# A change to a kernel

A Trainium2 kernel in raw Bass. Each change is traced through the code before it is run; then its result is given, and at the end why.

## The inputs

From the reference program:

~~~python
kernel_name = 'mk_recurrent_d1_jaxref_r8_b58ba0'
_drawn_inputs = setup_inputs
def setup_inputs(seed: int=0):
    np.random.seed(seed)
    _w = jnp.asarray
    def _L0_attn_setup():
        import jax, jax.numpy as jnp
        import numpy as np
        EMBED_DIM = 256
        NUM_HEADS = 32
        HEAD_DIM = EMBED_DIM // NUM_HEADS
        BATCH = 2
        SEQ_LEN = 256
        key = jax.random.key(seed)
        ks = jax.random.split(key, 5)
        scale = 1.0 / np.sqrt(EMBED_DIM)
        x = jax.random.normal(ks[0], (BATCH, SEQ_LEN, EMBED_DIM), dtype=jnp.float32)
        Wq = jax.random.normal(ks[1], (EMBED_DIM, EMBED_DIM), dtype=jnp.float32) * scale
        Wk = jax.random.normal(ks[2], (EMBED_DIM, EMBED_DIM), dtype=jnp.float32) * scale
        Wv = jax.random.normal(ks[3], (EMBED_DIM, EMBED_DIM), dtype=jnp.float32) * scale
        Wo = jax.random.normal(ks[4], (EMBED_DIM, EMBED_DIM), dtype=jnp.float32) * scale
        return {'x': x, 'Wq': Wq, 'Wk': Wk, 'Wv': Wv, 'Wo': Wo}
    _L0_attn_in = _L0_attn_setup()
    def _L0_ffn_setup():
        import jax, jax.numpy as jnp
        import numpy as np
        N_GROUP = 8
        TOPK_GROUP = 3
        TOP_K = 6
        ROUTED_SCALE = 1.0
        key = jax.random.key(seed)
        ks = jax.random.split(key, 8)
        B, S, H, I, E = (2, 256, 256, 128, 32)
        SI = 2 * I
        s = 0.02
        return {'hidden_states': jax.random.normal(ks[0], (B, S, H), jnp.float32), 'gate_weight': jax.random.normal(ks[1], (E, H), jnp.float32) * s, 'w1': jax.random.normal(ks[2], (E, I, H), jnp.float32) * s, 'w2': jax.random.normal(ks[3], (E, H, I), jnp.float32) * s, 'w3': jax.random.normal(ks[4], (E, I, H), jnp.float32) * s, 'sw1': jax.random.normal(ks[5], (SI, H), jnp.float32) * s, 'sw2': jax.random.normal(ks[6], (H, SI), jnp.float32) * s, 'sw3': jax.random.normal(ks[7], (SI, H), jnp.float32) * s}
    _L0_ffn_in = _L0_ffn_setup()
    _d = {'L0_attn_x': _L0_attn_in['x'], 'L0_attn_Wq': _L0_attn_in['Wq'], 'L0_attn_Wk': _L0_attn_in['Wk'], 'L0_attn_Wv': _L0_attn_in['Wv'], 'L0_attn_Wo': _L0_attn_in['Wo'], 'L0_ffn_gate_weight': _L0_ffn_in['gate_weight'], 'L0_ffn_w1': _L0_ffn_in['w1'], 'L0_ffn_w2': _L0_ffn_in['w2'], 'L0_ffn_w3': _L0_ffn_in['w3'], 'L0_ffn_sw1': _L0_ffn_in['sw1'], 'L0_ffn_sw2': _L0_ffn_in['sw2'], 'L0_ffn_sw3': _L0_ffn_in['sw3']}
    _x0 = _d['L0_attn_x']
    _d['L0_attn_x'] = jax.random.normal(jax.random.fold_in(jax.random.key(seed), 1), (8, 512, 256), dtype=_x0.dtype)
    del _x0
    return _d
def setup_inputs(seed=0):
    import zlib
    import numpy as np
    out = dict(_drawn_inputs(seed))
    spreads = {}
    factors = {'L0_attn_Wq': 7.196,
     'L0_attn_Wk': 7.267,
     'L0_attn_Wv': 7.167,
     'L0_attn_Wo': 7.189,
     'L0_ffn_gate_weight': 8.0,
     'L0_ffn_w1': 8.0,
     'L0_ffn_w2': 8.0,
     'L0_ffn_w3': 8.0,
     'L0_ffn_sw1': 7.606,
     'L0_ffn_sw2': 7.551,
     'L0_ffn_sw3': 7.53}
    for name, (base, spread) in spreads.items():
        noise = np.random.default_rng([zlib.crc32(name.encode()), seed]).standard_normal(out[name].shape)
        drawn = base * np.exp(spread * noise) if base else spread * noise
        out[name] = jnp.asarray(drawn.astype(out[name].dtype))
    for name, factor in factors.items():
        out[name] = (out[name] * factor).astype(out[name].dtype)
    return out
~~~

## The kernel

This version passes the check below. Parts that the changes do not touch are left out, as marked.

~~~python
from contextlib import ExitStack
import numpy as np
import concourse.bass as bass
from concourse import mybir
ALU = mybir.AluOpType
# ... lines 6 to 12 stand in the diff
B, S, H = 8, 512, 256
T = B * S
TILES = T // P
TB = S // P
HC = H // P
E, I, SI = 32, 128, 256
GROUPS, TOP_GROUPS, TOP_K = 8, 3, 6
PER_GROUP = E // GROUPS
HEAD_DIM = 8
SCALE = 1.0 / float(np.sqrt(HEAD_DIM))
EPS = 1e-5
XN_RING = 3
# ... lines 25 to 83 stand in the diff
            return ctx.enter_context(nc.sbuf_tensor(name, shape, dt))
        def sem(name):
            return ctx.enter_context(nc.semaphore(name))
        def sems(name, n):
            return [sem(f"{name}{i}") for i in range(n)]
        slots_d = nc.dram_tensor("slots_d", [SLOTS, H], F32).ap()
        ysh_d = nc.dram_tensor("ysh_d", [T, H], F32).ap()
        table_d = nc.dram_tensor("table_d", [2 * P], I32).ap()
        x_b, ysh_b = (a.rearrange("(b t p) c -> b p t c", t=TB, p=P) for a in (x, ysh_d))
        x_t, ysh_t, out_t = (a.rearrange("(t p) c -> t p c", p=P) for a in (x, ysh_d, out))
        w_all = sb("w_all", [P, E * WEXP])
        s_all = sb("s_all", [P, TILES * H])
        places = {"at": 0}
        early = sb("early", [P, 9632])
# ... lines 98 to 102 left out
            return v.rearrange("p (c n) -> p c n", c=c)
# ... lines 104 to 114 stand in the diff
        tri = sb("tri", [P, P], BF16)
        ones = sb("ones", [P, P], BF16)
        work = sb("work", [P, 9 * 512 + 2 * 1024])
        def part(at, n, c=None):
            return chunks(work[:, at:at + n], c) if c else work[:, at:at + n]
        g_s, a_s, p_s, r_s, m_s = (part(512 * k, 512, HC) for k in range(5))
        silu_s = [part(2560 + 512 * k, 512) for k in range(2)]
        hT_s = part(3584, 1024, HC)
        y_s = [part(4608 + 1024 * k, 1024, TB) for k in range(2)]
# ... lines 124 to 148 stand in the diff
        expd = shifted
        cnt_et, inc_et, pos, wts = gt, eq, pref, scores
        by_rank = carve(BATCH_ROWS * E)
# ... lines 152 to 156 left out
        row1, row2, row3 = (sb(n, [P, TB]) for n in ("row1", "row2", "row3"))
        slot_at = sb("slot_at", [P, GATHERS], I32)
        wk = sb("wk", [P, GATHERS])
        first = sb("first", [P, E])
# ... lines 161 to 168 left out
        at = places["at"] - BATCH_ROWS * E - 5 * gfull - 7 * full
# ... lines 170 to 174 left out
        expert, expert_i = sb("expert", [P, 2]), sb("expert_i", [P, 2], I32)
        table = sb("table", [P, 2], I32)
        stats = sb("stats", [P, TB, 6])
        mv = sb("mv", [P, TB, 2])
        var, std, rough, newt, rstd = (sb(n, [P, TB]) for n in ("var", "std", "rough", "newt", "rstd"))
        ps = ctx.enter_context(nc.psum_tensor("ps", [P, 8, 512], F32))
        s_const = sem("s_const")
# ... lines 182 to 190 stand in the diff
        s_var = sem("s_var")
        s_warm = sem("s_warm")
        s_std = sem("s_std")
# ... lines 194 to 203 stand in the diff
        s_shift = sem("s_shift")
        s_exp = sem("s_exp")
        s_sel = sem("s_sel")
# ... lines 207 to 210 left out
        s_table = sem("s_table")
        s_table_d = sem("s_table_d")
        s_tables = sem("s_tables")
        s_pads = sems("s_pads", B)
        s_disp = sems("s_disp", XN_RING)
# ... lines 216 to 218 left out
        s_silu = sem("s_silu")
        s_h = sem("s_h")
# ... lines 221 to 223 left out
        s_at = sem("s_at")
        s_mx = sem("s_mx")
        s_nmx = sem("s_nmx")
# ... lines 227 to 237 stand in the diff
        def turned_half(v, n):
            return v[:, :, 2 * n * P:(2 * n + 2) * P]
        def turned_psum(n):
# ... lines 241 to 253 stand in the diff
        ENG = mybir.EngineType
        @block.sync
# ... lines 256 to 326 stand in the diff
        def _(pool):
            pool.memset(ident[:], 0.0).then_inc(s_const, 1)
# ... lines 329 to 341 left out
            for b in range(B):
# ... lines 343 to 345 left out
                for t in range(TB):
                    for k in range(TOP_K):
                        at = b * BATCH_ROWS + t * TOP_K + k
                        pool.indirect_dma_start(slots_d[:, :], bass.IndirectOffsetOnAxis(ap=slot_at[:, at:at + 1], axis=0),
                                                xn[b % XN_RING][:, t, :], None, bounds_check=SLOTS - 1,
                                                oob_is_err=False).then_inc(s_disp[b % XN_RING], 16)
            stored = 0
# ... lines 353 to 359 stand in the diff
                    if at >= RING:
                        pool.wait_ge(s_acc, at - RING + 1)
                    pool.indirect_dma_start(gath[:, at % RING, :], None, slots_d[:, :],
                                            bass.IndirectOffsetOnAxis(ap=slot_at[:, at:at + 1], axis=0),
                                            bounds_check=SLOTS - 1, oob_is_err=False).then_inc(s_gath[at % RING], 16)
# ... lines 365 to 372 stand in the diff
            def turned(b):
                for n in range(2):
                    act.wait_ge(s_xt_ps, b * 2 + n + 1)
                    act.activation(turned_half(xnT[b % 2], n), turned_psum(n), ACT.Copy).then_inc(s_xt, 1)
            def gate_scores(b):
                act.wait_ge(s_lg_ps, b + 1)
# ... lines 379 to 421 stand in the diff
                        act.wait_ge(s_ysh[b % 2], 16 * (b // 2))
                    act.wait_ge(s_y_ps, b * 2 + n + 1)
                    act.activation(y_s[b % 2][:, 2 * n:2 * n + 2, :],
                                   ps[:, 6 + n, :].rearrange("p (t c) -> p t c", c=H), ACT.Copy).then_inc(s_y, 1)
                    if n == 0:
                        act.wait_ge(s_r_ps, b + 1)
                        act.activation(r_s, chunks(ps[:, 1, :]), ACT.Copy).then_inc(s_r, 1)
# ... lines 429 to 431 left out
                act.activation(m_s, chunks(ps[:, 1, :]), ACT.Copy).then_inc(s_m, 1)
                if not last:
                    gram(b + 1)
                for n in range(2):
                    act.wait_ge(s_at_ps, b * 2 + n + 1)
# ... lines 437 to 488 stand in the diff
            pe.wait_ge(s_gw, 16)
            def turn(b):
                for n in range(2):
                    pe.wait_ge(s_xn, b * TB + 2 * n + 2)
                    if n == 0 and b >= 2:
                        pe.wait_ge(s_at, b * 2 - 2)
# ... lines 495 to 501 left out
            def gate(b):
                if b >= 1:
                    pe.wait_ge(s_h, b * HC - 1)
                for t in range(TB):
                    if t % 2 == 0:
                        pe.wait_ge(s_xt, b * 2 + t // 2 + 1)
                    for c in range(HC):
                        mm = pe.matmul(ps[:, 4, t * E:(t + 1) * E], xnT[b % 2][:, c, t * P:(t + 1) * P],
                                       g_w[:, c, :], start=(c == 0), stop=(c == HC - 1))
                mm.then_inc(s_lg_ps, 1)
            def count(b):
                pe.wait_ge(s_sel, b + 1)
                pe.matmul(ps[:, count_bank(b), 0:full], ones[:], sel16[:], start=True, stop=True)
                pe.matmul(ps[:, count_bank(b), full:2 * full], tri[:], sel16[:], start=True, stop=True).then_inc(s_cnt, 1)
            def product(bank, lhs, rhs, done):
                for m in range(HC):
                    for k in range(HC):
# ... lines 519 to 530 stand in the diff
                    for k in range(HC):
                        at = (2 * n + t) * P
                        mm = pe.matmul(ps[:, bank + n, t * H:(t + 1) * H], lhs[:, k, at:at + P], rhs[:, k, :],
                                       start=(k == 0), stop=(k == HC - 1))
                mm.then_inc(done, 1)
            def gram(b, m):
                for t in range(TB):
                    mm = pe.matmul(ps[:, 0, m * H:(m + 1) * H], xn[b % XN_RING][:, t, m * P:(m + 1) * P],
                                   xn[b % XN_RING][:, t, :], start=(t == 0), stop=(t == TB - 1))
                mm.then_inc(s_g_ps, 1)
            def batch(b):
                last = b == B - 1
# ... lines 543 to 550 stand in the diff
                if b >= 1:
                    pe.wait_ge(s_m, b)
# ... lines 553 to 559 stand in the diff
                product(0, w_q, a_s, s_s_ps)
                if not last:
                    gate(b + 1)
                pe.wait_ge(s_h, b * HC + HC)
# ... lines 564 to 569 left out
                if not last:
                    gram(b + 1, 0)
# ... lines 572 to 580 stand in the diff
            turn(0)
            gate(0)
# ... lines 583 to 639 stand in the diff
            def normal(b):
                base = b * LN_STEPS
                for t in range(TB):
                    dve.bn_stats(stats[:, t, :], rows_of(b)[:, t * H:(t + 1) * H]).then_inc(s_stats, 1)
                dve.wait_ge(s_stats, b * TB + TB)
                for t in range(TB):
# ... lines 646 to 648 left out
                dve.tensor_scalar(var[:], mv[:, :, 1], EPS, None, ALU.add).then_inc(s_var, 1)
# ... lines 650 to 667 left out
            def then(ins):
                links["n"] += 1
                ins.then_inc(s_chain, 1)
                dve.wait_ge(s_chain, links["n"])
# ... lines 672 to 677 left out
            def choose(vals, n, k, above, same, prefix, chosen, again):
# ... lines 679 to 688 left out
                then(dve.tensor_tensor(chosen, above, prefix, ALU.add))
            def route(b):
# ... lines 691 to 700 stand in the diff
                then(dve.tensor_tensor(by(scores, E), by(expd, E), spread(row3[:], E), ALU.mult))
# ... lines 702 to 757 left out
            def weigh(b):
# ... lines 759 to 762 left out
                dve.tensor_tensor(ranked, every_rank(pos), top8[:, :, 0:TOP_K].unsqueeze(3).to_broadcast(
                    [P, TB, TOP_K, E]), ALU.is_equal)
# ... lines 765 to 771 stand in the diff
            def finish_table():
# ... lines 773 to 793 stand in the diff
                dve.wait_ge(s_s_ps, b + 1)
                dve.tensor_reduce(mx[:], chunks(ps[:, 0, :]), AX_X, ALU.max).then_inc(s_mx, 1)
                dve.wait_ge(s_mx, b + 1)
                dve.tensor_scalar(nmx[:], mx[:], -SCALE, None, ALU.mult).then_inc(s_nmx, 1)
# ... lines 798 to 800 left out
# ... lines 801 to 807 stand in the diff
                if b + 2 < B:
                    normal(b + 2)
# ... lines 810 to 816 stand in the diff
            normal(1)
            dve.wait_ge(s_const, 13)
            dve.tensor_copy(tile_row[:], tile_i[:])
            dve.memset(first[:], 0.0)
            for v in (grown, moved):
# ... lines 822 to 830 stand in the diff
            for c in range(2, B):
                dve.wait_ge(s_x[c], 16)
# ... lines 833 to 879 stand in the diff
# ... lines 880 to 902 left out
~~~

## The check

Each version is built for the chip and then run in the instruction-level simulator with its race detector on. The run must end, and the outputs must be finite and agree with the reference within bounds. A version can fail by a data race, a semaphore race, a deadlock, NaN or inf, wrong values, a read of memory that it has not written, or a refusal by the build. The simulator fills memory that was never written with NaN and refuses most reads of bytes that still belong to an earlier tile. The race detector takes semaphore waits and drains, with what follows from them, as order. Queue order serves between TensorE's matmuls and transposes, except in the row-tile case below; on another engine it does not order a compute instruction's write after an earlier compute instruction's read, whatever the distance. It also counts as data races, when nothing orders them, two engines on one PSUM bank and 32-partition quadrant, reads included; two matmuls from different row tiles of one tiling mode into one bank and quadrant; and two Pool instructions in which different Q7 cores both read or both write the same 16 partitions, the cores being counted from each operand's start partition. A wait on an engine's compute instruction covers its earlier compute instructions. Most reads of SBUF or PSUM bytes last written under another tensor's name are refused, padding included.

## Change 1, to the kernel above

~~~diff
--- before.py
+++ after.py
@@ -6,7 +6,6 @@
 ACT = mybir.ActivationFunctionType
 F32 = mybir.dt.float32
 BF16 = mybir.dt.bfloat16
-F16 = mybir.dt.float16
 I32 = mybir.dt.int32
 AX_X = mybir.AxisListType.X
 P = 128
@@ -25,59 +24,23 @@
 BATCH_ROWS = TB * TOP_K
 WEXP = HC * 2 * I + H
 EB = E // B
-HALF = EB // 2
-X_UP, W_UP = 256.0, 64.0
-PARTS = ((0, 0), (0, 1), (1, 0))
 SLOT_TILES = T * TOP_K // P + E
-PAIRS, UNROLL = SLOT_TILES // 2, 6
-RING = 2 * UNROLL
+PAIRS, DEEP = SLOT_TILES // 2, 6
+RING = 2 * DEEP
+HELD = 12
 GATHERS = TILES * TOP_K
 GATHER_PAIRS = GATHERS // 2
-BEHIND = 4 * UNROLL
+BEHIND = 4 * DEEP
 SLOTS = SLOT_TILES * P
-class Item:
-    def __init__(self, round, c):
-        self.round, self.c = round, c
-        self.static = isinstance(round, int)
-        self.n = round * UNROLL + c
-        self.slot = c % UNROLL
-    def rounds(self, each, back=0):
-        return self.round * each + each * ((self.c - back) // UNROLL)
-    def behind(self, k):
-        return not self.static or self.n >= k
 def registers(nc, engine, table, at, n, most):
     return nc.values_load_multi_w_load_instructions(
         table[0:1, bass.ds(at, n)], engines=[engine], min_val=0, max_val=most,
         skip_runtime_bounds_check_because="the tables' entries are bounded where they are computed")[1]
-def staged(eng, stages, numbers=None):
-    first = min(-lead for _, lead, _ in stages) // UNROLL
-    last = -(-max(n - lead for _, lead, n in stages) // UNROLL)
-    def busy(r):
-        return [[0 <= r * UNROLL + c + lead < n for c in range(UNROLL)] for _, lead, n in stages]
-    def even(r):
-        return r >= 1 and all(all(b) or not any(b) for b in busy(r)) and all(
-            r * UNROLL + lead >= (UNROLL if lead > -BEHIND else 2 * UNROLL) for (_, lead, _), b in zip(stages, busy(r)) if any(b))
-    def one(round, r):
-        loaded = numbers(round, r) if numbers else None
-        for c in range(UNROLL):
-            for k, (stage, lead, _) in enumerate(stages):
-                if busy(r)[k][c]:
-                    item = Item(round, c + lead)
-                    if loaded:
-                        item.number = lambda h, at=c + lead: loaded[2 * at + h]
-                    stage(item)
-    r = first
-    while r < last:
-        same = r
-        while even(r) and same < last and even(same) and busy(same) == busy(r):
-            same += 1
-        if same - r >= 2:
-            with eng.Fori(r, same) as k:
-                one(k, r)
-            r = same
-        else:
-            one(r, r)
-            r += 1
+def in_steps(*stages):
+    for s in range(min(-lead for _, lead, _ in stages), max(n - lead for _, lead, n in stages)):
+        for stage, lead, n in stages:
+            if 0 <= s + lead < n:
+                stage(s + lead)
 def gated_attention_moe(nc, x, wq, wk_, wvT, wo, gwT, wexp, sw13T, sw2T, out):
     with ExitStack() as ctx:
         def sb(name, shape, dt=F32):
@@ -104,11 +67,7 @@
         xn = [chunks(carve(TB * H), TB) for _ in range(XN_RING)]
         xnT = [chunks(carve(HC * S)) for _ in range(2)]
         w_q, w_k, w_vT, w_o, sw2 = (chunks(carve(HC * H)) for _ in range(5))
-        raw_at = (2 * TB * H, 2 * HC * S + XN_RING * TB * H + 5 * HC * H)
-        raw_last = [early[:, at:at + HALF * WEXP].rearrange("p (e c) -> p e c", e=HALF) for at in raw_at]
-        sw13_raw = w_all[:, (E - 2) * WEXP:(E - 2) * WEXP + 2 * HC * SI]
-        sw13 = sb("sw13", [P, 2, 2, HC, SI], F16)
-        xnT16 = sb("xnT16", [P, 2, HC, S], F16)
+        sw13 = sb("sw13", [P, 2, HC, SI])
         g_w = sb("g_w", [P, HC, E])
         pad = sb("pad", [P, H])
         ident = sb("ident", [P, P])
@@ -124,25 +83,20 @@
         mx, nmx, rsum, rinv = (sb(n, [P, HC]) for n in ("mx", "nmx", "rsum", "rinv"))
         slot = part(0, RING * H, RING)
         at = RING * H
-        xT = [part(at + 2 * H * k, 2 * H).bitcast(F16).rearrange("p (s h c n) -> p s h c n", s=2, h=2, c=HC)
-              for k in range(2)]
-        at += 4 * H
+        xT = [part(at + 2 * H * k, 2 * H).rearrange("p (h c n) -> p h c n", h=2, c=HC) for k in range(2)]
         silu_e, h_e = ([part(at + (2 * n + k) * 2 * I, 2 * I, 2) for k in range(2)] for n in range(2))
         at += 8 * I
-        hT_e = [part(at + 2 * P * k, 2 * P).bitcast(F16).rearrange("p (s h n) -> p s h n", s=2, h=2) for k in range(2)]
+        hT_e = [part(at + 2 * P * k, 2 * P, 2) for k in range(2)]
         at += 4 * P
         g_l = [part(at + H * k, H) for k in range(2)]
         assert at + 2 * H <= work.shape[1]
         gath = early[:, 0:RING * H].rearrange("p (k c) -> p k c", k=RING)
-        at = raw_at[0] + HALF * WEXP
-        w_off = early[0:1, at:at + SLOT_TILES].bitcast(I32)
-        assert RING * H <= at and at + SLOT_TILES <= XN_RING * TB * H + HC * S
-        at = XN_RING * TB * H + HC * S
-        y_e = early[:, at:at + RING * H].rearrange("p (k c) -> p k c", k=UNROLL)
+        w_off = sb("w_off", [1, 2 * P], I32)
+        at = RING * H
+        y_e = early[:, at:at + RING * H].rearrange("p (k c) -> p k c", k=DEEP)
         at += RING * H
         x_l, ysh_l, o_l = ([early[:, at + (2 * n + k) * H:at + (2 * n + k + 1) * H] for k in range(2)] for n in range(3))
-        assert at + 6 * H <= places["at"] + HALF * WEXP
-        w16 = w_all[:].bitcast(F16)
+        assert at + 6 * H <= places["at"]
         full, gfull = TB * E, TB * GROUPS
         logits, shifted, scores, masked, gt, eq, pref, sel = (carve(full) for _ in range(8))
         gs, ggt, geq, gpref, gsel = (carve(gfull) for _ in range(5))
@@ -182,9 +136,6 @@
         s_w = sem("s_w")
         s_gw = sem("s_gw")
         s_wexp = sem("s_wexp")
-        s_wlast = sem("s_wlast")
-        s_whi = sem("s_whi")
-        s_wlo = sem("s_wlo")
         s_x = sems("s_x", B)
         s_stats = sem("s_stats")
         s_ln = sem("s_ln")
@@ -194,10 +145,7 @@
         s_xn = sem("s_xn")
         s_xt_ps = sem("s_xt_ps")
         s_xt = sem("s_xt")
-        s_xthi = sem("s_xthi")
-        s_xtlo = sem("s_xtlo")
-        s_sw_raw = sem("s_sw_raw")
-        s_swhi, s_swlo = sem("s_swhi"), sem("s_swlo")
+        s_sw13 = sem("s_sw13")
         s_lg_ps = sem("s_lg_ps")
         s_lg = sem("s_lg")
         s_chain = sem("s_chain")
@@ -227,11 +175,10 @@
         s_ex = sem("s_ex")
         s_ri = sem("s_ri")
         s_ysh = sems("s_ysh", 2)
-        s_slot = sems("s_slot", UNROLL)
+        s_slot = sems("s_slot", DEEP)
         s_eT_ps, s_eab_ps, s_ehT_ps, s_ey_ps = (sem(n) for n in ("s_eT_ps", "s_eab_ps", "s_ehT_ps", "s_ey_ps"))
-        s_eThi, s_eT, s_esilu, s_eh = (sem(n) for n in ("s_eThi", "s_eT", "s_esilu", "s_eh"))
-        s_ehThi, s_ehT, s_ey = (sem(n) for n in ("s_ehThi", "s_ehT", "s_ey"))
-        s_store = sems("s_store", UNROLL)
+        s_eT, s_esilu, s_eh, s_ehT, s_ey = (sem(n) for n in ("s_eT", "s_esilu", "s_eh", "s_ehT", "s_ey"))
+        s_store = sems("s_store", DEEP)
         s_gath = sems("s_gath", RING)
         s_xl, s_yshl, s_out = (sems(n, 2) for n in ("s_xl", "s_yshl", "s_out"))
         s_acc, s_gate, s_sg, s_o = (sem(n) for n in ("s_acc", "s_gate", "s_sg", "s_o"))
@@ -241,13 +188,8 @@
             return chunks(ps[:, 2 + n, :])
         def count_bank(b):
             return 2 if b == 0 else 5
-        def weights_of(b, low):
-            return w16[:, b * (EB * 2 * WEXP):(b + 1) * (EB * 2 * WEXP)].rearrange(
-                "p (e c) -> p e c", e=EB)[:, :, low * WEXP:(low + 1) * WEXP]
-        def raw_weights(b):
-            return w_all[:, (b + 1) * (EB * WEXP):(b + 2) * (EB * WEXP)].rearrange("p (e c) -> p e c", e=EB)
         def up(p):
-            return ps[:, 2 + p.slot % 2, :].rearrange("p (h w n) -> p h w n", h=2, w=2)
+            return ps[:, 2 + p % 2, :].rearrange("p (h w n) -> p h w n", h=2, w=2)
         def rows_of(b):
             return s_all[:, b * TB * H:(b + 1) * TB * H]
         block = ctx.enter_context(nc.Block())
@@ -256,71 +198,60 @@
         def _(sp):
             def load_x(b):
                 sp.dma_start(rows_of(b).rearrange("p (t c) -> p t c", c=H), x_b[b]).then_inc(s_x[b], 16)
-            def load_rest():
-                for dst, src in ((w_k, wk_), (w_q, wq), (sw2, sw2T), (w_o, wo), (w_vT, wvT)):
-                    sp.dma_start(dst, src.rearrange("(c p) n -> p c n", p=P)).then_inc(s_w, 16)
-                for b in range(2, B):
-                    load_x(b)
             for b in range(2):
                 load_x(b)
+            for dst, src in ((w_k, wk_), (w_q, wq), (sw2, sw2T), (w_o, wo), (w_vT, wvT)):
+                sp.dma_start(dst, src.rearrange("(c p) n -> p c n", p=P)).then_inc(s_w, 16)
             sp.wait_ge(s_const, 2)
             at = 0
             for b in range(B):
                 to = (b + 1) * BATCH_ROWS + E
+                if b >= 2:
+                    sp.wait_ge(s_sel, b - 1)
+                    load_x(b)
                 sp.dma_start(slots_d[at * P:to * P].rearrange("(n p) c -> p n c", p=P),
                              pad[:].unsqueeze(1).to_broadcast([P, to - at, H])).then_inc(s_pads[b], 16)
                 at = to
-                if b == 0:
-                    load_rest()
             sp.wait_ge(s_table, 1)
-            sp.wait_ge(s_disp[2], 16 * BATCH_ROWS * 2)
-            sp.wait_ge(s_at, 2 * (B - 1))
-            for k in range(2):
-                at = ((B - 1) * EB + k * HALF) * WEXP
-                sp.dma_start(raw_last[k], wexp[:, at:at + HALF * WEXP].rearrange("p (e c) -> p e c", e=HALF)).then_inc(
-                    s_wlast, 16)
             with nc.allow_non_contiguous_dma(reason="a small table"):
                 sp.dma_start(table_d.rearrange("(c p) -> p c", p=P), table[:]).then_inc(s_table_d, 16)
             sp.wait_ge(s_table_d, 16)
-            sp.dma_start(w_off, table_d[0:SLOT_TILES].unsqueeze(0)).then_inc(s_tables, 16)
-            sp.wait_ge(s_tables, 16)
+            sp.dma_start(w_off[:], table_d.unsqueeze(0)).then_inc(s_tables, 16)
             for k, n in enumerate((3, 3, 2)):
                 sp.wait_ge(s_disp[k], 16 * BATCH_ROWS * n)
             sp.wait_ge(s_at, 2 * B)
             for k in range(2):
                 sp.wait_ge(s_ysh[k], 16 * (B // 2))
-            sp.wait_ge(s_wlo, B + 1)
             def rows_of_pair(p):
-                return slots_d[bass.ds(p.n * (2 * P), 2 * P), :].rearrange("(h p) c -> p h c", p=P)
+                return slots_d[p * (2 * P):(p + 1) * (2 * P), :].rearrange("(h p) c -> p h c", p=P)
             def load_slots(p):
-                if p.behind(UNROLL):
-                    sp.wait_ge(s_eT_ps, p.n - UNROLL + 1)
-                sp.dma_start(slot[:, 2 * p.slot:2 * p.slot + 2, :], rows_of_pair(p)).then_inc(s_slot[p.slot], 16)
+                k = p % DEEP
+                if p >= DEEP:
+                    sp.wait_ge(s_eT_ps, p - DEEP + 1)
+                sp.dma_start(slot[:, 2 * k:2 * k + 2, :], rows_of_pair(p)).then_inc(s_slot[k], 16)
             def store_y(p):
-                sp.wait_ge(s_ey, p.n + 1)
-                sp.dma_start(rows_of_pair(p), y_e[:, p.slot, :].rearrange("p (h c) -> p h c", h=2)).then_inc(
-                    s_store[p.slot], 16)
-            def token_tile(q):
-                return q.round * 2 + (q.c // 3), (q.c // 3) % 2
+                sp.wait_ge(s_ey, p + 1)
+                sp.dma_start(rows_of_pair(p), y_e[:, p % DEEP, :].rearrange("p (h c) -> p h c", h=2)).then_inc(
+                    s_store[p % DEEP], 16)
             def load_shared(q):
-                if q.slot % 3 == 2:
-                    t, k = token_tile(q)
-                    if q.behind(2 * 3):
+                if q % 3 == 2:
+                    t = q // 3
+                    if t >= 2:
                         sp.wait_ge(s_acc, t * TOP_K - 2 * TOP_K + 1)
-                    sp.dma_start(ysh_l[k], ysh_t[t] if q.static else ysh_d[bass.ds(t * P, P), :]).then_inc(s_yshl[k], 16)
+                    sp.dma_start(ysh_l[t % 2], ysh_t[t]).then_inc(s_yshl[t % 2], 16)
             def load_x_again(q):
-                if q.slot % 3 == 0:
-                    t, k = token_tile(q)
-                    if q.behind(2 * 3):
+                if q % 3 == 0:
+                    t = q // 3
+                    if t >= 2:
                         sp.wait_ge(s_o, t - 1)
-                    sp.dma_start(x_l[k], x_t[t] if q.static else x[bass.ds(t * P, P), :]).then_inc(s_xl[k], 16)
+                    sp.dma_start(x_l[t % 2], x_t[t]).then_inc(s_xl[t % 2], 16)
             def store_out(q):
-                if q.slot % 3 == 0:
-                    t, k = token_tile(q)
+                if q % 3 == 0:
+                    t = q // 3
                     sp.wait_ge(s_o, t + 1)
-                    sp.dma_start(out_t[t] if q.static else out[bass.ds(t * P, P), :], o_l[k]).then_inc(s_out[k], 16)
-            staged(sp, [(store_y, -2, PAIRS), (load_slots, UNROLL, PAIRS), (load_shared, -BEHIND + UNROLL, GATHER_PAIRS),
-                        (load_x_again, -BEHIND, GATHER_PAIRS), (store_out, -BEHIND - UNROLL, GATHER_PAIRS)])
+                    sp.dma_start(out_t[t], o_l[t % 2]).then_inc(s_out[t % 2], 16)
+            in_steps((store_y, -2, PAIRS), (load_slots, DEEP, PAIRS), (load_shared, -BEHIND + DEEP, GATHER_PAIRS),
+                     (load_x_again, -BEHIND, GATHER_PAIRS), (store_out, -BEHIND - DEEP, GATHER_PAIRS))
             for k in range(2):
                 sp.wait_ge(s_out[k], 16 * (TILES // 2))
         @block.gpsimd
@@ -353,7 +284,7 @@
             for t in range(TILES):
                 complete = min(-(-((t + 1) * TOP_K + E - 1) // 2), PAIRS)
                 for pair in range(stored, complete):
-                    pool.wait_ge(s_store[pair % UNROLL], 16 * (pair // UNROLL + 1))
+                    pool.wait_ge(s_store[pair % DEEP], 16 * (pair // DEEP + 1))
                 stored = complete
                 for k in range(TOP_K):
                     at = t * TOP_K + k
@@ -365,8 +296,7 @@
         @block.scalar
         def _(act):
             act.dma_start(g_w[:], gwT.rearrange("(c p) n -> p c n", p=P)).then_inc(s_gw, 16)
-            act.dma_start(sw13_raw.rearrange("p (w c n) -> p w c n", w=2, c=HC),
-                          sw13T.rearrange("w (c p) n -> p w c n", p=P)).then_inc(s_sw_raw, 16)
+            act.dma_start(sw13[:], sw13T.rearrange("w (c p) n -> p w c n", p=P)).then_inc(s_sw13, 16)
             def root(b):
                 act.wait_ge(s_var, b + 1)
                 act.activation(std[:], var[:], ACT.Sqrt).then_inc(s_std, 1)
@@ -379,43 +309,27 @@
                 if b >= 1:
                     act.wait_ge(s_shift, b)
                 act.activation(logits, ps[:, 4, 0:full], ACT.Copy).then_inc(s_lg, 1)
-                for n in range(2):
-                    act.activation(turned_half(xnT16[:, 0], n), turned_psum(n), ACT.Copy, scale=X_UP).then_inc(s_xthi, 1)
                 act.wait_ge(s_shift, b + 1)
                 act.activation(expd, shifted, ACT.Exp).then_inc(s_exp, 1)
-            def high_weights(b):
-                act.wait_ge(s_wexp, b * 16 + 16)
-                if b >= 1:
-                    act.wait_ge(s_wlo, b)
-                act.activation(weights_of(b, 0), raw_weights(b), ACT.Copy, scale=W_UP).then_inc(s_whi, 1)
-            def high_weights_last():
-                act.wait_ge(s_wlast, 32)
-                act.wait_ge(s_wlo, B - 1)
-                for k in range(2):
-                    act.activation(weights_of(B - 1, 0)[:, k * HALF:(k + 1) * HALF], raw_last[k], ACT.Copy,
-                                   scale=W_UP).then_inc(s_whi, 1)
             def gram(b):
                 act.wait_ge(s_g_ps, b * HC + HC)
                 act.activation(g_s, chunks(ps[:, 0, :]), ACT.Copy).then_inc(s_g, 1)
             def batch(b):
                 last = b == B - 1
-                if not last:
-                    act.dma_start(w_all[:, (b + 1) * (EB * WEXP):(b + 2) * (EB * WEXP)],
-                                  wexp[:, b * (EB * WEXP):(b + 1) * (EB * WEXP)]).then_inc(s_wexp, 16)
+                act.dma_start(w_all[:, b * (EB * WEXP):(b + 1) * (EB * WEXP)],
+                              wexp[:, b * (EB * WEXP):(b + 1) * (EB * WEXP)]).then_inc(s_wexp, 16)
                 act.wait_ge(s_a_ps, b + 1)
                 act.activation(a_s, chunks(ps[:, 1, :]), ACT.Copy).then_inc(s_a, 1)
                 for m in range(HC):
                     act.wait_ge(s_ab_ps, b * HC + m + 1)
-                    act.activation(silu_s[m], ps[:, 4 + 2 * m, :], ACT.Silu, scale=1.0 / (X_UP * W_UP)).then_inc(s_silu, 1)
+                    act.activation(silu_s[m], ps[:, 4 + 2 * m, :], ACT.Silu).then_inc(s_silu, 1)
                 if not last:
                     turned(b + 1)
                 act.wait_ge(s_nmx, b + 1)
                 for c in range(HC):
                     act.activation(p_s[:, c, :], ps[:, 0, c * H:(c + 1) * H], ACT.Exp, bias=nmx[:, c:c + 1],
                                    scale=SCALE, accum_out=rsum[:, c:c + 1]).then_inc(s_ex, 1)
-                if last:
-                    high_weights_last()
-                else:
+                if not last:
                     gate_scores(b + 1)
                 for n in range(2):
                     if n == 0 and b >= 2:
@@ -437,52 +351,39 @@
                     act.activation(rows_of(b)[:, n * 2 * H:(n + 1) * 2 * H], ps[:, 2 + n, :], ACT.Copy).then_inc(s_at, 1)
                 if b + 2 < B:
                     root(b + 2)
-                if not last:
-                    high_weights(b)
             act.wait_ge(s_const, 2)
             act.activation(std[:, 0:1], pad[:, 0:1], ACT.Sqrt).then_inc(s_warm, 1)
             act.wait_ge(s_warm, 1)
             root(0)
-            act.wait_ge(s_sw_raw, 16)
-            act.activation(sw13[:, 0].rearrange("p w c n -> p (w c n)"), sw13_raw, ACT.Copy, scale=W_UP).then_inc(s_swhi, 1)
             turned(0)
             root(1)
             gate_scores(0)
             gram(0)
             for b in range(B):
                 batch(b)
-            def high_rows(p):
-                if p.behind(2):
-                    act.wait_ge(s_eab_ps, p.n - 1)
-                act.wait_ge(s_eT_ps, p.n + 1)
-                act.activation(xT[p.slot % 2][:, 0].rearrange("p h c n -> p (h c n)"), ps[:, 0, :], ACT.Copy,
-                               scale=X_UP).then_inc(s_eThi, 1)
+            def turned_rows(p):
+                if p >= 2:
+                    act.wait_ge(s_eab_ps, p - 1)
+                act.wait_ge(s_eT_ps, p + 1)
+                act.activation(xT[p % 2].rearrange("p h c n -> p (h c n)"), ps[:, 0, :], ACT.Copy).then_inc(s_eT, 1)
             def silu(p):
-                if p.behind(2):
-                    act.wait_ge(s_eh, p.n - 1)
-                act.wait_ge(s_eab_ps, p.n + 1)
-                act.activation(silu_e[p.slot % 2], up(p)[:, :, 0, :], ACT.Silu,
-                               scale=1.0 / (X_UP * W_UP)).then_inc(s_esilu, 1)
+                if p >= 2:
+                    act.wait_ge(s_eh, p - 1)
+                act.wait_ge(s_eab_ps, p + 1)
+                act.activation(silu_e[p % 2], up(p)[:, :, 0, :], ACT.Silu).then_inc(s_esilu, 1)
             def gate(q):
-                if q.slot % 3 == 2:
-                    t = q.round * 2 + q.c // 3
-                    if q.behind(2 * 3):
+                if q % 3 == 2:
+                    t = q // 3
+                    if t >= 2:
                         act.wait_ge(s_o, t - 1)
                     act.wait_ge(s_acc, t * TOP_K + TOP_K)
-                    act.activation(g_l[(q.c // 3) % 2], ps[:, 1, 0:H], ACT.Silu).then_inc(s_gate, 1)
-            def turned_hidden(p):
-                if p.behind(2):
-                    act.wait_ge(s_ey_ps, p.n - 1)
-                act.wait_ge(s_ehT_ps, p.n + 1)
-                act.activation(hT_e[p.slot % 2][:, 0].rearrange("p h n -> p (h n)"), ps[:, 4 + p.slot % 2, 0:2 * P],
-                               ACT.Copy).then_inc(s_ehThi, 1)
+                    act.activation(g_l[t % 2], ps[:, 1, 0:H], ACT.Silu).then_inc(s_gate, 1)
             def evict(p):
-                if p.behind(UNROLL):
-                    act.wait_ge(s_store[p.slot], p.rounds(16))
-                act.wait_ge(s_ey_ps, p.n + 1)
-                act.activation(y_e[:, p.slot, :], ps[:, 6 + p.slot % 2, :], ACT.Copy).then_inc(s_ey, 1)
-            staged(act, [(high_rows, 2, PAIRS), (silu, 1, PAIRS), (gate, -BEHIND, GATHER_PAIRS), (turned_hidden, 0, PAIRS),
-                         (evict, -1, PAIRS)])
+                if p >= DEEP:
+                    act.wait_ge(s_store[p % DEEP], p // DEEP * 16)
+                act.wait_ge(s_ey_ps, p + 1)
+                act.activation(y_e[:, p % DEEP, :], ps[:, 6 + p % 2, :], ACT.Copy).then_inc(s_ey, 1)
+            in_steps((turned_rows, 2, PAIRS), (silu, 1, PAIRS), (gate, -BEHIND, GATHER_PAIRS), (evict, -1, PAIRS))
         @block.tensor
         def _(pe):
             pe.wait_ge(s_const, 13)
@@ -519,12 +420,11 @@
                         mm = pe.matmul(ps[:, bank, m * H:(m + 1) * H], lhs[:, k, m * P:(m + 1) * P], rhs[:, k, :],
                                        start=(k == 0), stop=(k == HC - 1))
                 mm.then_inc(done, 1)
-            def shared_up(m):
+            def shared_up(b, m):
                 for w in range(2):
-                    for n, (w_low, x_low) in enumerate(PARTS):
-                        for k in range(HC):
-                            mm = pe.matmul(ps[:, 4 + 2 * m + w, :], sw13[:, w_low, w, k, m * P:(m + 1) * P],
-                                           xnT16[:, x_low, k, :], start=(n == 0 and k == 0), stop=(n == 2 and k == HC - 1))
+                    for k in range(HC):
+                        mm = pe.matmul(ps[:, 4 + 2 * m + w, :], sw13[:, w, k, m * P:(m + 1) * P],
+                                       xnT[b % 2][:, k, :], start=(k == 0), stop=(k == HC - 1))
                 mm.then_inc(s_ab_ps, 1)
             def half_by_tile(n, bank, lhs, rhs, done):
                 for t in range(2):
@@ -543,8 +443,8 @@
                 pe.wait_ge(s_lg, b + 1)
                 if b >= 1:
                     pe.wait_ge(s_pos, b + 1)
-                pe.wait_ge(s_xtlo, b * 2 + 2)
-                shared_up(0)
+                pe.wait_ge(s_xt, b * 2 + 2)
+                shared_up(b, 0)
                 if b == 0:
                     count(b)
                 pe.wait_ge(s_g, b + 1)
@@ -553,7 +453,7 @@
                 product(1, g_s, w_k, s_a_ps)
                 if b >= 1:
                     pe.wait_ge(s_y, b * 2)
-                shared_up(1)
+                shared_up(b, 1)
                 if not last:
                     turn(b + 1)
                 pe.wait_ge(s_a, b + 1)
@@ -572,9 +472,7 @@
                     gram(b + 1, 1)
                     count(b + 1)
                 pe.wait_ge(s_m, b + 1)
-                if not last:
-                    pe.wait_ge(s_xtlo, b * 2 + 4)
-                else:
+                if last:
                     pe.wait_ge(s_at, b * 2)
                 for n in range(2):
                     half_by_tile(n, 2, xnT[b % 2], m_s, s_at_ps)
@@ -583,57 +481,54 @@
             for m in range(HC):
                 gram(0, m)
             pe.wait_ge(s_w, 16 * 5)
-            pe.wait_ge(s_swlo, 1)
+            pe.wait_ge(s_sw13, 16)
             for b in range(B):
                 batch(b)
             pe.wait_ge(s_tables, 16)
-            pe.wait_ge(s_wlo, B + 1)
+            pe.wait_ge(s_wexp, 16 * B)
             pe.wait_ge(s_at, 2 * B)
             pe.wait_ge(s_y, 2 * B)
+            at_weights = {}
+            def hold(p):
+                if p % HELD == 0:
+                    lo, hi = 2 * max(p - 3, 0), 2 * min(p + HELD, PAIRS)
+                    at_weights.update(zip(range(lo, hi), registers(nc, ENG.PE, w_off, lo, hi - lo, (E - 1) * WEXP)))
             def turn_rows(p):
-                if p.behind(1):
-                    pe.wait_ge(s_eT, p.n)
-                pe.wait_ge(s_slot[p.slot], p.rounds(16) + 16)
+                if p >= 1:
+                    pe.wait_ge(s_eT, p)
+                pe.wait_ge(s_slot[p % DEEP], p // DEEP * 16 + 16)
                 for h in range(2):
                     for c in range(HC):
                         mm = pe.transpose(ps[:, 0, (h * HC + c) * P:(h * HC + c + 1) * P],
-                                          slot[:, 2 * p.slot + h, c * P:(c + 1) * P], ident[:])
+                                          slot[:, 2 * (p % DEEP) + h, c * P:(c + 1) * P], ident[:])
                 mm.then_inc(s_eT_ps, 1)
             def hidden(p):
-                pe.wait_ge(s_eT, p.n + 1)
-                if p.behind(2):
-                    pe.wait_ge(s_eh, p.n - 1)
+                hold(p)
+                pe.wait_ge(s_eT, p + 1)
+                if p >= 2:
+                    pe.wait_ge(s_eh, p - 1)
                 for h in range(2):
-                    for n, (x_low, w_low) in enumerate(PARTS):
-                        for k in range(HC):
-                            mm = pe.matmul(ps[:, 2 + p.slot % 2, h * 2 * I:(h + 1) * 2 * I], xT[p.slot % 2][:, x_low, h, k, :],
-                                           w16[:, bass.ds(p.number(h) + w_low * WEXP + k * 2 * I, 2 * I)],
-                                           start=(n == 0 and k == 0), stop=(n == 2 and k == HC - 1))
+                    for k in range(HC):
+                        mm = pe.matmul(ps[:, 2 + p % 2, h * 2 * I:(h + 1) * 2 * I], xT[p % 2][:, h, k, :],
+                                       w_all[:, bass.ds(at_weights[2 * p + h] + k * 2 * I, 2 * I)],
+                                       start=(k == 0), stop=(k == HC - 1))
                 mm.then_inc(s_eab_ps, 1)
             def turn_hidden(p):
-                pe.wait_ge(s_eh, p.n + 1)
-                if p.behind(2):
-                    pe.wait_ge(s_ehT, p.n - 1)
+                pe.wait_ge(s_eh, p + 1)
+                if p >= 2:
+                    pe.wait_ge(s_ehT, p - 1)
                 for h in range(2):
-                    mm = pe.transpose(ps[:, 4 + p.slot % 2, h * P:(h + 1) * P], h_e[p.slot % 2][:, h, :], ident[:])
+                    mm = pe.transpose(ps[:, 4 + p % 2, h * P:(h + 1) * P], h_e[p % 2][:, h, :], ident[:])
                 mm.then_inc(s_ehT_ps, 1)
             def expert_out(p):
-                pe.wait_ge(s_ehT, p.n + 1)
-                if p.behind(2):
-                    pe.wait_ge(s_ey, p.n - 1)
+                pe.wait_ge(s_ehT, p + 1)
+                if p >= 2:
+                    pe.wait_ge(s_ey, p - 1)
                 for h in range(2):
-                    for n, (h_low, w_low) in enumerate(PARTS):
-                        mm = pe.matmul(ps[:, 6 + p.slot % 2, h * H:(h + 1) * H], hT_e[p.slot % 2][:, h_low, h, :],
-                                       w16[:, bass.ds(p.number(h) + w_low * WEXP + HC * 2 * I, H)],
-                                       start=(n == 0), stop=(n == 2))
+                    mm = pe.matmul(ps[:, 6 + p % 2, h * H:(h + 1) * H], hT_e[p % 2][:, h, :],
+                                   w_all[:, bass.ds(at_weights[2 * p + h] + HC * 2 * I, H)], start=True, stop=True)
                 mm.then_inc(s_ey_ps, 1)
-            def offsets(round, r):
-                lo, hi = (min(max(UNROLL * r + e, 0), PAIRS) for e in (-1, UNROLL + 2))
-                if lo >= hi:
-                    return {}
-                at = registers(nc, ENG.PE, w_off, round * RING + 2 * (lo - UNROLL * r), 2 * (hi - lo), (E - 1) * 2 * WEXP)
-                return {2 * (lo - UNROLL * r) + k: v for k, v in enumerate(at)}
-            staged(pe, [(turn_hidden, 0, PAIRS), (expert_out, -1, PAIRS), (turn_rows, 3, PAIRS), (hidden, 2, PAIRS)], offsets)
+            in_steps((turn_hidden, 0, PAIRS), (expert_out, -1, PAIRS), (turn_rows, 3, PAIRS), (hidden, 2, PAIRS))
         @block.vector
         def _(dve):
             LN_STEPS = 8
@@ -691,10 +586,6 @@
                 dve.wait_ge(s_lg, b + 1)
                 then(dve.tensor_reduce(row1[:], by(logits, E), AX_X, ALU.max))
                 dve.tensor_tensor(by(shifted, E), by(logits, E), spread(row1[:], E), ALU.subtract).then_inc(s_shift, 1)
-                for n in range(2):
-                    dve.wait_ge(s_xthi, b * 2 + n + 1)
-                    dve.scalar_tensor_tensor(turned_half(xnT16[:, 1], n), turned_psum(n), X_UP, turned_half(xnT16[:, 0], n),
-                                             ALU.mult, ALU.subtract).then_inc(s_xtlo, 1)
                 dve.wait_ge(s_exp, b + 1)
                 then(dve.tensor_reduce(row2[:], by(expd, E), AX_X, ALU.add))
                 then(dve.reciprocal(row3[:], row2[:]))
@@ -765,7 +656,7 @@
                 then(dve.tensor_tensor(wts, masked, sel, ALU.mult))
                 dve.tensor_reduce(row1[:], by(wts, E), AX_X, ALU.add)
                 then(dve.tensor_tensor(ranked, ranked, every_rank(wts), ALU.mult))
-                then(dve.tensor_scalar(row2[:], row1[:], 1e-20, W_UP, ALU.add, ALU.mult))
+                then(dve.tensor_scalar(row2[:], row1[:], 1e-20, None, ALU.add))
                 dve.reciprocal(row3[:], row2[:])
                 then(dve.tensor_reduce(to, by(by_rank, E), AX_X, ALU.add))
                 then(dve.tensor_tensor(by(to, TOP_K), by(to, TOP_K), spread(row3[:], TOP_K), ALU.mult))
@@ -773,21 +664,10 @@
                 then(dve.tensor_copy(expert_i[:], expert[:]))
                 then(dve.tensor_scalar(expert_i[:], expert_i[:], E - 1, None, ALU.bitwise_and))
                 then(dve.tensor_copy(expert[:], expert_i[:]))
-                dve.tensor_scalar(table[:], expert[:], float(2 * WEXP), None, ALU.mult).then_inc(s_table, 1)
+                dve.tensor_scalar(table[:], expert[:], float(WEXP), None, ALU.mult).then_inc(s_table, 1)
             def hidden(b, m):
                 dve.wait_ge(s_silu, b * HC + m + 1)
-                dve.scalar_tensor_tensor(hT_s[:, m, :], ps[:, 5 + 2 * m, :], 1.0 / (X_UP * W_UP), silu_s[m],
-                                         ALU.mult, ALU.mult).then_inc(s_h, 1)
-            def low_weights(b):
-                dve.wait_ge(s_whi, b + 1)
-                dve.scalar_tensor_tensor(weights_of(b, 1), raw_weights(b), W_UP, weights_of(b, 0),
-                                         ALU.mult, ALU.subtract).then_inc(s_wlo, 1)
-            def low_weights_last():
-                for k in range(2):
-                    dve.wait_ge(s_whi, B + k)
-                    dve.scalar_tensor_tensor(weights_of(B - 1, 1)[:, k * HALF:(k + 1) * HALF], raw_last[k], W_UP,
-                                             weights_of(B - 1, 0)[:, k * HALF:(k + 1) * HALF],
-                                             ALU.mult, ALU.subtract).then_inc(s_wlo, 1)
+                dve.tensor_tensor(hT_s[:, m, :], ps[:, 5 + 2 * m, :], silu_s[m], ALU.mult).then_inc(s_h, 1)
             def batch(b):
                 hidden(b, 0)
                 hidden(b, 1)
@@ -801,7 +681,6 @@
                 for c in range(HC):
                     dve.tensor_scalar(p_s[:, c, :], p_s[:, c, :], rinv[:, c:c + 1], None, ALU.mult).then_inc(s_p, 1)
                 if b == B - 1:
-                    low_weights_last()
                     return
                 route(b + 1)
                 place(b + 1)
@@ -810,7 +689,6 @@
                 weigh(b + 1)
                 if b + 2 == B:
                     finish_table()
-                low_weights(b)
             dve.wait_ge(s_x[0], 16)
             normal(0)
             dve.wait_ge(s_x[1], 16)
@@ -822,9 +700,6 @@
                 dve.memset(v[:, :, 0:1], 0.0)
             dve.memset(steps[:, 0:1], 0.0)
             then(dve.memset(expert[:], 0.0))
-            dve.wait_ge(s_swhi, 1)
-            dve.scalar_tensor_tensor(sw13[:, 1].rearrange("p w c n -> p (w c n)"), sw13_raw, W_UP,
-                                     sw13[:, 0].rearrange("p w c n -> p (w c n)"), ALU.mult, ALU.subtract).then_inc(s_swlo, 1)
             route(0)
             place(0)
             weigh(0)
@@ -833,47 +708,40 @@
             for b in range(B):
                 batch(b)
             def sums(q):
-                t = q.round * 2 + q.c // 3
-                if q.slot % 3 == 0:
-                    if q.behind(3):
+                t, k = q // 3, q // 3 % 2
+                if q % 3 == 0:
+                    if t >= 1:
                         dve.wait_ge(s_gate, t)
-                    dve.wait_ge(s_yshl[(q.c // 3) % 2], q.round * 16 + 16 * (q.c // 6) + 16)
-                for h in range(2):
-                    k = 2 * q.slot + h
-                    at = 2 * q.n + h
-                    so_far = ysh_l[(q.c // 3) % 2] if q.slot % 3 == 0 and h == 0 else ps[:, 1, 0:H]
-                    if q.behind(1) or h:
+                    dve.wait_ge(s_yshl[k], 16 * (t // 2) + 16)
+                for at in (2 * q, 2 * q + 1):
+                    if at >= 1:
                         dve.wait_ge(s_acc, at)
-                    dve.wait_ge(s_gath[k], q.rounds(16) + 16)
-                    dve.scalar_tensor_tensor(ps[:, 1, 0:H], gath[:, k, :], wk[:, bass.ds(at, 1)], so_far,
-                                             ALU.mult, ALU.add).then_inc(s_acc, 1)
-                if q.slot % 3 == 1 and q.behind(3):
-                    finish(t - 1, (q.c // 3 - 1) % 2, q.round * 16 + 16 * ((q.c - 3) // 6), q.behind(9))
-            def finish(t, k, before, reused):
+                    dve.wait_ge(s_gath[at % RING], 16 * (at // RING) + 16)
+                    dve.scalar_tensor_tensor(ps[:, 1, 0:H], gath[:, at % RING, :], wk[:, at:at + 1],
+                                             ysh_l[k] if at % TOP_K == 0 else ps[:, 1, 0:H], ALU.mult, ALU.add).then_inc(s_acc, 1)
+                if q % 3 == 1 and t >= 1:
+                    finish(t - 1)
+            def finish(t):
+                k = t % 2
                 dve.wait_ge(s_gate, t + 1)
-                dve.tensor_tensor(g_l[k], g_l[k], s_all[:, bass.ds(t * H, H)], ALU.mult).then_inc(s_sg, 1)
+                dve.tensor_tensor(g_l[k], g_l[k], s_all[:, t * H:(t + 1) * H], ALU.mult).then_inc(s_sg, 1)
                 dve.wait_ge(s_sg, t + 1)
-                dve.wait_ge(s_xl[k], before + 16)
-                if reused:
-                    dve.wait_ge(s_out[k], before)
+                dve.wait_ge(s_xl[k], 16 * (t // 2) + 16)
+                if t >= 2:
+                    dve.wait_ge(s_out[k], 16 * (t // 2))
                 dve.tensor_tensor(o_l[k], g_l[k], x_l[k], ALU.add).then_inc(s_o, 1)
-            def low_rows(p):
-                dve.wait_ge(s_eThi, p.n + 1)
-                dve.scalar_tensor_tensor(xT[p.slot % 2][:, 1].rearrange("p h c n -> p (h c n)"), ps[:, 0, :], X_UP,
-                                         xT[p.slot % 2][:, 0].rearrange("p h c n -> p (h c n)"),
-                                         ALU.mult, ALU.subtract).then_inc(s_eT, 1)
             def hidden_rows(p):
-                dve.wait_ge(s_esilu, p.n + 1)
-                if p.behind(2):
-                    dve.wait_ge(s_ehT_ps, p.n - 1)
-                dve.scalar_tensor_tensor(h_e[p.slot % 2], up(p)[:, :, 1, :], 1.0 / (X_UP * W_UP),
-                                         silu_e[p.slot % 2], ALU.mult, ALU.mult).then_inc(s_eh, 1)
-            def low_hidden(p):
-                dve.wait_ge(s_ehThi, p.n + 1)
-                dve.tensor_tensor(hT_e[p.slot % 2][:, 1].rearrange("p h n -> p (h n)"), ps[:, 4 + p.slot % 2, 0:2 * P],
-                                  hT_e[p.slot % 2][:, 0].rearrange("p h n -> p (h n)"), ALU.subtract).then_inc(s_ehT, 1)
-            staged(dve, [(sums, -BEHIND, GATHER_PAIRS), (low_rows, 2, PAIRS), (hidden_rows, 1, PAIRS), (low_hidden, 0, PAIRS)])
-            finish(TILES - 1, (TILES - 1) % 2, 16 * ((TILES - 1) // 2), True)
+                dve.wait_ge(s_esilu, p + 1)
+                if p >= 2:
+                    dve.wait_ge(s_ehT_ps, p - 1)
+                dve.tensor_tensor(h_e[p % 2], up(p)[:, :, 1, :], silu_e[p % 2], ALU.mult).then_inc(s_eh, 1)
+            def turned_hidden(p):
+                dve.wait_ge(s_ehT_ps, p + 1)
+                if p >= 2:
+                    dve.wait_ge(s_ey_ps, p - 1)
+                dve.tensor_copy(hT_e[p % 2].rearrange("p h n -> p (h n)"), ps[:, 4 + p % 2, 0:2 * P]).then_inc(s_ehT, 1)
+            in_steps((sums, -BEHIND, GATHER_PAIRS), (hidden_rows, 1, PAIRS), (turned_hidden, 0, PAIRS))
+            finish(TILES - 1)
 def kernel(L0_attn_x, L0_attn_Wq, L0_attn_Wk, L0_attn_Wv, L0_attn_Wo, L0_ffn_gate_weight, L0_ffn_w1, L0_ffn_w2,
            L0_ffn_w3, L0_ffn_sw1, L0_ffn_sw2, L0_ffn_sw3):
     import concourse.bacc as bacc
~~~

### Trace

1. Hunks in order.
 - Constants: F16, HALF, PARTS and the scales go; UNROLL becomes DEEP = 6, RING = 12, HELD = 12.
 - `staged` with `Fori` becomes the unrolled `in_steps`.
 - `sw13` turns fp32; `xnT16` and the raw aliases go.
 - `work` and `early` layouts: `xT`, `hT_e`, `w_off`, `y_e`, `x_l`.
 - Semaphores for the split weights go; `s_sw13` comes.
 - sync: x loads for b >= 2 move into the pad loop behind `sp.wait_ge(s_sel, b - 1)`; table and staging loops rewritten.
 - gpsimd: `s_store` index renamed.
 - scalar: weights load straight into `w_all`; splitting removed.
 - tensor: single fp32 products, offsets by `hold`.
 - vector: low parts removed, W_UP dropped from `weigh`, `sums` and `finish` rewritten.

2. Space. `sw13` holds 2·2·256 fp32 = 4096 B, as the fp16 pair did (2·2·2·256·2 B). `xnT16` frees 4096 B and `w_off` adds 1024 B. The total shrinks.

3. `early`. `xn` takes 0..3072, `xnT` 3072..5120, and the five weights 5120..7680. `gath` is 0..3072, `y_e` 3072..6144, and `x_l`, `ysh_l`, `o_l` 6144..7680. The assert compares 7680 with 7680 and holds. `y_e` is first written after `s_ey_ps` reaches 1, which covers PE's earlier reads of `xnT` and the weights. The first `ysh_l` load, at step 18, follows `store_y(16)`, whose wait is `s_ey` >= 17. The reuse of `early` is ordered.

4. `work`. `slot` is 0..3072 and `at = 3072`. `xT[0]` is 3072..3584 and `xT[1]` 3584..4096. The line `at += 4 * H` is among the removed lines and nothing replaces it, so `silu_e, h_e` start at 3072 as well: `silu_e[0]` 3072..3328, `silu_e[1]` 3328..3584, `h_e[0]` 3584..3840, `h_e[1]` 3840..4096. They lie on top of `xT`. Is every pair of accesses ordered all the same?
 - `silu(0)` writes `silu_e[0]` at step -1, and `hidden_rows(0)` on DVE reads it after `s_esilu` >= 1.
 - At step 0 `turned_rows(2)` writes `xT[0]`, the same bytes, after `s_eab_ps` >= 1 and `s_eT_ps` >= 3. PE's `turn_rows(2)` waits on `s_eT` >= 2 and `s_slot`, not on `s_eh`. Nothing orders this write after DVE's read.
 - `hidden_rows(0)` writes `h_e[0]` in `xT[1]` while PE's `hidden(1)` reads `xT[1]`; `hidden(1)` has no `s_eh` wait since p < 2.
 This is a race in the expert phase, if the run gets that far.

5. sync, the new order. The program loads x for b = 0, 1, then the five weights, waits on `s_const`, then loops b = 0..7:
 - b = 0, 1: pads only.
 - b = 2: `wait_ge(s_sel, 1)`, `load_x(2)`, pads.
 - b = 3: `wait_ge(s_sel, 2)`, `load_x(3)`, pads.
 - b = 7: `wait_ge(s_sel, 6)`, `load_x(7)`, pads.
 Who raises `s_sel`, and can it reach 2 while x of batch 3 is absent? The increment is in lines left out. PE's `count(b)` waits `s_sel` >= b + 1 before reading `sel16`, and `count(0)` and `count(1)` read different contents of that one buffer. So a value of 2 stands for the selection of batch 1.

6. Where that selection is made. On DVE the printed order is `route(0)`, `place(0)`, `weigh(0)`, then the unchanged lines `for c in range(2, B):` / `dve.wait_ge(s_x[c], 16)`, then `for b in range(B): batch(b)`. `route(b + 1)` stands inside `batch(b)`, so `route(1)` comes only after DVE has passed the waits for all of `s_x[2]`..`s_x[7]`. The line numbers agree: the hunk from 822 ends with `weigh(0)` at 830, the wait loop is 831 and 832, and the next hunk opens at 833 with the batch loop.
 - c = 2: `route(0)` has put `s_sel` at 1, sync issues `load_x(2)`, `s_x[2]` reaches 16, and DVE goes on.
 - c = 3: DVE waits `s_x[3]` >= 16. That increment comes only from `load_x(3)`, which sync holds behind `s_sel` >= 2.
 - `s_sel` = 2 needs `route(1)`, which sits behind DVE's wait.

7. Could another engine supply the second `s_sel`? The selection of batch 1 needs `shifted`, which `route(1)` on DVE writes, and `s_chain` steps on the same queue. If a left-out increment were counted twice per batch, `count(1)` in the unchanged code would read `sel16` before batch 1 fills it, which a passing version excludes. Before the change `load_rest()` issued the x loads for b >= 2 after the first pads with no `s_sel` wait, so the DVE loop could pass. The cycle DVE -> `s_x[3]` -> sync -> `s_sel` -> DVE is closed on every schedule.

8. Remaining places.
 - scalar: `s_wexp` counts 8 DMAs and PE waits 16·8; each weight slice is written once.
 - Removing the `s_xtlo` wait before `half_by_tile`: `gate(b + 1)` has already waited `s_xt` >= 2b + 4, which covers ACT's reads of banks 2 and 3.
 - `weigh`: W_UP undid the scaled weights, so both leave together.
 - `w_off` is read at 0..223 of 256 entries, all loaded from `table_d`.
 - `finish` waits `s_xl` and `s_out` per two tiles, consistent with two buffers.
 - `hold` loads up to 30 registers at a time; the allocator's limit is not printed, and the Trainium skill does not say.

9. Weighing. There are two faults. The overlay in `work` would be a data race, but only in the expert phase, after PE's wait on `s_tables`. The wait cycle closes before DVE enters `batch(0)`, so no batch completes and the expert phase is not reached. The forecast is that sync stands at `s_sel` >= 2, DVE at `s_x[3]` >= 16, and the others starve behind them: a deadlock.

Verdict before the run: it deadlocks (chance of passing: 2 in 100).

### Result

The version deadlocked.

~~~text
DeadlockException: Deadlock detected!
simulate(): machine quiescent with 9 timeline(s) still parked — deadlock:
  Core 0: DVE waits for SP, SP waits for DVE.
  Core 0: DVE is stuck at I-10857 (EventSemaphore, just before kernel.py:670): s_x3 (Sem107) is 0 and must be >= 16. SP I-66 (DMACopy, kernel.py:200) would add 16, but SP is stuck at it.
  Core 0: SP is stuck at I-66 (DMACopy, kernel.py:200): s_sel (Sem126) is 1 and must be >= 2. DVE I-10921 (TensorCopy, kernel.py:599) would add 1, but comes 39 instructions after I-10857, where DVE is stuck; 6 more instructions would add to it.
  Core 0: PL is stuck at I-817 (EventSemaphore, just before kernel.py:280): s_slots (Sem129) is 1 and must be >= 2. DVE I-10971 (TensorScalarPtr, kernel.py:641) would add 1, but comes 71 instructions after I-10857, where DVE is stuck; 6 more instructions would add to it.
  Core 0: ACT is stuck at I-2241 (Activation, kernel.py:330): s_nmx (Sem163) is 0 and must be >= 1. DVE I-10866 (TensorScalarPtr, kernel.py:677) would add 1, but comes 6 instructions after I-10857, where DVE is stuck; 7 more instructions would add to it.
  Core 0: PE is stuck at I-3677 (EventSemaphore, just before kernel.py:410): s_h (Sem157) is 0 and must be >= 1. DVE I-10860 (TensorTensor, kernel.py:670) would add 1, but comes 3 instructions after I-10857, where DVE is stuck; 15 more instructions would add to it.
~~~

## Trying a fix

Steps 5 to 7 found this wait cycle: DVE at s_x3 (0 of 16), SP at s_sel (1 of 2) before load_x(3). PL, ACT and PE await DVE's s_slots, s_nmx and s_h. Step 4's overlap of xT with silu_e and h_e is separate and needs its own mend.

~~~diff
--- before.py
+++ after.py
@@ -85,4 +85,5 @@
         at = RING * H
         xT = [part(at + 2 * H * k, 2 * H).rearrange("p (h c n) -> p h c n", h=2, c=HC) for k in range(2)]
+        at += 4 * H
         silu_e, h_e = ([part(at + (2 * n + k) * 2 * I, 2 * I, 2) for k in range(2)] for n in range(2))
         at += 8 * I
@@ -686,4 +687,5 @@
                 place(b + 1)
                 if b + 2 < B:
+                    dve.wait_ge(s_x[b + 2], 16)
                     normal(b + 2)
                 weigh(b + 1)
@@ -704,6 +706,4 @@
             place(0)
             weigh(0)
-            for c in range(2, B):
-                dve.wait_ge(s_x[c], 16)
             for b in range(B):
                 batch(b)
~~~

normal(b + 2) now awaits only its own x rows. Their load needs s_sel at b + 1, which route(b) has already supplied, so the cycle opens while the staggered loads stay. With 4 * H restored, silu_e starts at 4096 and g_l ends at 6144, inside the 6656 columns of work. The remaining risk is a fault in left-out lines or in the expert phase, which the failing run never reached; the printed waits there look complete. Chance of passing: 83 in 100.

The patched version passed the check.

The pass confirms that the wait cycle is gone; the patched version was not run on a chip. The patch cures it by moving each wait to its use, adds no order and keeps the staggered loads. That `route(b)` supplies the count rests on a left-out increment. The run passed with both mends together: neither `at += 4 * H` nor the moved wait was tested alone. No further place needs mending in the printed lines.

## Why change 1 failed

A wait must not stand on its queue before an instruction on which its own increment depends; this follows from the code's queue order. `load_rest()`, free of `s_sel` waits, kept that true. The Trainium skill's page on debugging hangs lists unsatisfiable waits as a cause, so a chip would hang too (not run). For the overlay, likewise: two views of `work` may share columns only where every two accesses to a shared column, one of them a write, are ordered.

The trace in hindsight. The forecast before the run was right. Step 6 decided it, with step 7 excluding another source of the second `s_sel`; the message bears both out.

Step 3 is false in "The first `ysh_l` load, at step 18, follows `store_y(16)`, whose wait is `s_ey` >= 17": `load_shared` loads only when `q % 3 == 2`, so the first load is q = 2 at step 20, after `store_y(18)` and `s_ey` >= 19. The conclusion stands.

The overlay of step 4 is real by the printed offsets, but no run reached its race; the patched version restores the offset and lacks it. Step 6 placed the `s_sel` increment behind DVE's wait from left-out lines; the message confirms it as a DVE TensorCopy. The register limit of step 8 did not bind: the failing version was built and reached the simulator, and the patched version keeps `hold` unchanged.

To carry over. When a load is moved behind a progress semaphore, check whether the engine that raises that semaphore waits for the load earlier on its own queue, and count the trips up to the first value that cannot be reached.
